# Layer 0 `below` compares shared out to the Pool engine, with its score-row handshakes, adjacency loads and the DIRECT schedule rearranged

A Trainium2 kernel in raw Bass, reviewed for correctness before it was run.

## The reference

~~~python
import numpy as np
import jax
import jax.numpy as jnp
def _softmax(x, axis=-1):
    return jax.nn.softmax(x, axis=axis)
def _gelu(x):
    return jax.nn.gelu(x, approximate=True)
def _silu(x):
    return jax.nn.silu(x)
def _sigmoid(x):
    return jax.nn.sigmoid(x)
def _layernorm(x, axis=-1, eps=1e-05):
    m = jnp.mean(x, axis=axis, keepdims=True)
    v = jnp.var(x, axis=axis, keepdims=True)
    return (x - m) / jnp.sqrt(v + eps)
def _scatter_add(tgt, idx, src, axis=0):
    return tgt.at[idx].add(src)
def _segment_sum(src, seg, n):
    return jax.ops.segment_sum(src, seg, n)
kernel_name = 'mk_adj_resnorm_d2_adj_r2_dfec11'
def setup_inputs(seed: int=0):
    np.random.seed(seed)
    _w = jnp.asarray
    def _rec_inputs():
        import jax
        import jax.numpy as jnp
        _gk = jax.random.key(seed)
        x = -0.000929 + 1 * jax.random.normal(jax.random.fold_in(_gk, 1), (4096, 128), jnp.float32)
        _a = jax.random.bernoulli(jax.random.fold_in(_gk, 2), 0.000976562, (4096, 4096))
        _a = jnp.logical_or(_a, jnp.swapaxes(_a, -1, -2))
        _a = jnp.logical_or(_a, jnp.eye(4096, dtype=bool))
        adj = _a.astype(jnp.int32)
        return (x, adj)
    x, adj = _rec_inputs()
    def _L0_gnn_setup():
        import jax, jax.numpy as jnp
        import numpy as np
        NEG_INF = -9000000000000000.0
        ALPHA = 0.2
        key = jax.random.key(seed)
        k1, k2, k3, k4 = jax.random.split(key, 4)
        N, F_IN, H, D = (4096, 128, 4, 32)
        h = jax.random.normal(k1, (N, F_IN), dtype=jnp.float32)
        adj = jax.random.randint(k2, (N, N), 0, 2, dtype=jnp.int32)
        W = jax.random.normal(k3, (F_IN, H * D), dtype=jnp.float32) * (1.0 / np.sqrt(F_IN))
        a = jax.random.normal(k4, (1, H, 2 * D), dtype=jnp.float32)
        return {'h': h, 'adj': adj, 'W': W, 'a': a}
    _L0_gnn_all = _L0_gnn_setup()
    _L0_gnn_in = {k: v for k, v in _L0_gnn_all.items() if k in ('W', 'a')}
    del _L0_gnn_all
    def _L1_gnn_setup():
        import jax, jax.numpy as jnp
        import numpy as np
        EPS = 1e-07
        MAX_NORM = 1.0 - 0.001
        ALPHA = 0.2
        NEG_INF = -9000000000000000.0
        def _proj(x, max_norm=MAX_NORM):
            norm = jnp.clip(jnp.linalg.norm(x, axis=-1, keepdims=True), EPS)
            return jnp.where(norm > max_norm, x / norm * max_norm, x)
        def _logmap0(x):
            norm = jnp.clip(jnp.linalg.norm(x, axis=-1, keepdims=True), EPS, 1.0 - EPS)
            return jnp.arctanh(norm) * x / norm
        def _expmap0(v):
            norm = jnp.clip(jnp.linalg.norm(v, axis=-1, keepdims=True), EPS)
            return jnp.tanh(norm) * v / norm
        key = jax.random.key(seed)
        k1, k2, k3 = jax.random.split(key, 3)
        N, D = (6144, 128)
        x = jax.random.normal(k1, (N, D), dtype=jnp.float32) * 0.01
        adj = jax.random.randint(k2, (N, N), 0, 2, dtype=jnp.int32)
        a = jax.random.normal(k3, (2 * D, 1), dtype=jnp.float32) * 0.2
        a = _proj(a, 0.9)
        return {'x': x, 'adj': adj, 'a': a}
    _L1_gnn_all = _L1_gnn_setup()
    _L1_gnn_in = {k: v for k, v in _L1_gnn_all.items() if k in ('a',)}
    del _L1_gnn_all
    return {'x': x, 'adj': adj, 'L0_gnn_W': _L0_gnn_in['W'], 'L0_gnn_a': _L0_gnn_in['a'], 'L1_gnn_a': _L1_gnn_in['a']}
def reference(x, adj, L0_gnn_W, L0_gnn_a, L1_gnn_a):
    import jax
    import jax.numpy as jnp
    def _L0_gnn_ref(h, adj, W, a):
        import jax, jax.numpy as jnp
        import numpy as np
        NEG_INF = -9000000000000000.0
        ALPHA = 0.2
        N = h.shape[0]
        H = a.shape[1]
        D = a.shape[2] // 2
        Wh = (h @ W).reshape(N, H, D)
        a_src = a[0, :, :D]
        a_dst = a[0, :, D:]
        s_src = jnp.einsum('nhd,hd->nh', Wh, a_src)
        s_dst = jnp.einsum('nhd,hd->nh', Wh, a_dst)
        e = s_src[:, None, :] + s_dst[None, :, :]
        e = jnp.where(e >= 0, e, ALPHA * e)
        e = jnp.where(adj[:, :, None] > 0, e, NEG_INF)
        attention = jax.nn.softmax(e, axis=1)
        h_prime = jnp.einsum('ijh,jhd->ihd', attention, Wh)
        return jax.nn.elu(h_prime.reshape(N, H * D))
    def _L1_gnn_ref(x, adj, a):
        import jax, jax.numpy as jnp
        import numpy as np
        EPS = 1e-07
        MAX_NORM = 1.0 - 0.001
        ALPHA = 0.2
        NEG_INF = -9000000000000000.0
        def _proj(x, max_norm=MAX_NORM):
            norm = jnp.clip(jnp.linalg.norm(x, axis=-1, keepdims=True), EPS)
            return jnp.where(norm > max_norm, x / norm * max_norm, x)
        def _logmap0(x):
            norm = jnp.clip(jnp.linalg.norm(x, axis=-1, keepdims=True), EPS, 1.0 - EPS)
            return jnp.arctanh(norm) * x / norm
        def _expmap0(v):
            norm = jnp.clip(jnp.linalg.norm(v, axis=-1, keepdims=True), EPS)
            return jnp.tanh(norm) * v / norm
        D = a.shape[0] // 2
        x_tan = _logmap0(x)
        wh1 = x_tan @ a[:D]
        wh2 = x_tan @ a[D:]
        e = jax.nn.leaky_relu(wh1 + wh2.T, ALPHA)
        scores = jnp.where(adj > 0, e, NEG_INF)
        attention = jax.nn.softmax(scores, axis=1)
        x_tan_prime = attention @ x_tan
        return _proj(_expmap0(x_tan_prime))
    x = _layernorm(x + _L0_gnn_ref(x, adj, L0_gnn_W, L0_gnn_a), axis=-1)
    x = _layernorm(x + _L1_gnn_ref(x, adj, L1_gnn_a), axis=-1)
    return x
_drawn_inputs = setup_inputs
def setup_inputs(seed=0):
    import zlib
    import numpy as np
    out = dict(_drawn_inputs(seed))
    spreads = {}
    factors = {}
    for name, (base, spread) in spreads.items():
        noise = np.random.default_rng([zlib.crc32(name.encode()), seed]).standard_normal(out[name].shape)
        drawn = base * np.exp(spread * noise) if base else spread * noise
        out[name] = jnp.asarray(drawn.astype(out[name].dtype))
    for name, factor in factors.items():
        out[name] = (out[name] * factor).astype(out[name].dtype)
    return out
~~~

## The kernel before

This version passed the check below.

Parts that the change does not touch are left out, as marked.

~~~python
import concourse.bass as bass
from concourse import mybir
from contextlib import ExitStack
F32, BF16, FP8, I32, U8, U16 = (mybir.dt.float32, mybir.dt.bfloat16, mybir.dt.float8e4, mybir.dt.int32, mybir.dt.uint8,
                                mybir.dt.uint16)
ALU = mybir.AluOpType
ACT = mybir.ActivationFunctionType
AXX = mybir.AxisListType.X
P = 128
SLOPE = 0.2
NEG_INF = 9.0e15
EPS = 1e-7
MAX_NORM = 1.0 - 0.001
LN_EPS = 1e-5
BANK = 512
PARTS = 3
TWO = 0x40
BOTH_SIGNS = float(0x8080)
ONE_TO_TWO = 8.0 / 7.0
LARGEST_SCORE = (40.0, 75.0)
LEAST_SCORE = (40.0, 100.0)
LARGEST_VARIANCE = 1e30
class Chain:
    def __init__(self, engine, semaphore):
        self.engine, self.semaphore, self.count = engine, semaphore, 0
    def post(self, instruction):
        self.count += 1
        instruction.then_inc(self.semaphore, 1)
        return self.count
    def need(self, count):
        self.engine.wait_ge(self.semaphore, count)
    def __call__(self, instruction):
        self.need(self.post(instruction))
def newton_root(step, root, square, scratch):
    e = step.engine
    step(e.tensor_scalar(root, root, 1e-30, None, ALU.max))
    step(e.reciprocal(scratch, root))
    step(e.tensor_tensor(scratch, scratch, square, ALU.mult))
    step(e.tensor_tensor(root, root, scratch, ALU.add))
    step(e.tensor_scalar(root, root, 0.5, None, ALU.mult))
def over(ap, tiles, width):
    return ap.rearrange("p (t o) -> p t o", o=1).broadcast_to([P, tiles, width])
def two_layer_gat(nc, x, adj, W, a0, a1, out):
    N, F = x.shape
    H, D = a0.shape[1], a0.shape[2] // 2
    T = N // P
    PAIRS = N // (2 * P)
    x_rows = x.rearrange("(q p r) f -> p q (r f)", p=P, r=2)
    out_rows = out.rearrange("(q p r) f -> p q (r f)", p=P, r=2)
    adj_blocks = adj.rearrange("(q p r) n -> p q r n", p=P, r=2)
    def paired(ap):
        return ap.rearrange("p (q r) f -> p q (r f)", r=2)
    CT = 8
    C = CT * P
    NC = T // CT
    JU = 4
    UH = T // JU
    U = H * UH
    NB = CT // 2
    SLOTS, ABOVE_SLOTS = 6, 2
    K0 = D + 1
    K1 = F + 1
    W0 = 2 * PARTS * K0
    ON_ACT = [who == "A" for who in
              "VAVAAVAA" "AVAVAAVA" "AVAVAAVA" "AVAVAAVA"
              "AVAAVAAA" "AVAAVAAA" "AVAAVAAA" "AVAAVAAA"
              "AVAAVAAA" "AVAAVAAA" "AVAAVAAA" "AVAAVAAA"
              "AVAAVAAA" "AVAAVAAA" "AVAAVAAA" "AAAAVAAA"]
    DIRECT = [how == "D" for how in
              "DDDDDDDD" "DD-D----" "DD-D----" "DD-D----"
              "DD------" "DD------" "DD------" "DD------"
              "DD------" "DD------" "DD------" "DD------"
              "DD-DD-D-" "DD-DD-D-" "DD-DD-D-" "DD-D-D--"]
    GQ = 8
    QT = PAIRS // GQ
    Q = CT * QT
    QUARTERS = 4
    AHEAD = 4
    LAG = 4
    TAKE_AT = 1
    PIECES_AT = [3, 4, 5, 6, 11, 13]
    def groups_at(c, u):
        first, last = (12, 27) if c == 0 else (6, 27)
        if not first <= u <= last or c + 1 == NC:
            return range(0)
        n, k = last - first + 1, u - first
        return range(k * Q // n, (k + 1) * Q // n)
    RT = 4
    R = RT * P
    NR = T // RT
    GT = 8
    NG = T // GT
    W1 = 2 * PARTS * K1
    CHECKS = 32
    CHECK = N * N // P // 4 // CHECKS
    EARLY = T - CT
    score_rows = nc.dram_tensor("score_rows", (2 * H, N), F32, kind="Internal").ap()
    score_rows1 = nc.dram_tensor("score_rows1", (1, N), F32, kind="Internal").ap()
    general_rows1 = nc.dram_tensor("general_rows1", (1, N), F32, kind="Internal").ap()
    values_kept = nc.dram_tensor("values_kept", (P, T, F), F32, kind="Internal").ap()
    masks_kept = nc.dram_tensor("masks_kept", (NC, P, PAIRS, C // 2), I32, kind="Internal").ap()
    ctx = ExitStack()
    with ctx:
        def sb(name, shape, dt=F32, where=ctx):
            return where.enter_context(nc.sbuf_tensor(name, shape, dt))
        def sem(name):
            return ctx.enter_context(nc.semaphore(name))
        def sems(*names):
            return [sem(n) for n in names]
        ident = sb("ident", [P, P])
        feat = sb("feat", [P, T, F])
        a1_spread = sb("a1_spread", [P, 2, F])
        scores = sb("scores", [P, T, 2 * H])
        var = sb("var", [P, T])
        dots = sb("dots", [P, 2, T])
        flag = sb("flag", [1, 1], I32)
        bank = [ctx.enter_context(nc.psum_tensor(f"bank{i}", [P, BANK], F32)) for i in range(8)]
# ... lines 118 to 127 left out
        masks = sb("masks", [P, 2, T * C], FP8, fast)
        ring = sb("ring", [P, SLOTS + ABOVE_SLOTS, JU * C], FP8, fast)
        adj_tiles = sb("adj_tiles", [P, AHEAD, N], FP8, fast)
        s_rows = sb("s_rows", [P, 2, C], F32, fast)
        ident_b = sb("ident_b", [P, P], BF16, fast)
        evac = sb("evac", [P, CT, 2, K0], F32, fast)
# ... lines 134 to 161 left out
        def three(ap):
            return ap if len(ap.shape) == 3 else ap.rearrange("p (q k) -> p q k", q=PARTS)
        def moving_part(g, side, q):
            if g == 0:
# ... lines 166 to 176 left out
        def of_ring(*shape):
# ... lines 178 to 181 left out
            taken_at[0] = lo + size
            assert taken_at[0] <= (SLOTS + ABOVE_SLOTS) * JU * C // 4
            return ring_f[:, lo:lo + size]
        late_sides = [of_ring(GT, K1).rearrange("p (t k) -> p t k", k=K1) for _ in range(2)]
# ... lines 186 to 200 left out
        CB = len(check_in)
        s_rows1 = s_rows[:, 0, :].rearrange("p (y i) -> p y i", y=2)
        sides_of_run = [[masks[:, y, b * T * R:(b + 1) * T * R] for b in range(2)] for y in range(2)]
        def j_tile(half, k):
            return half.rearrange("p (q i r) -> p q i r", i=C, r=2)[:, k // 2, :, k % 2]
        def j_tile1(half, j):
            return half.rearrange("p (q i r) -> p q i r", i=R, r=2)[:, j // 2, :, j % 2]
        XPARTS = 4
        x_in = sems(*(f"x_in{k}" for k in range(XPARTS)))
        small_in, ident_zero, ident_ready, ones_ready, ident_b_ready = sems(
            "small_in", "ident_zero", "ident_ready", "ones_ready", "ident_b_ready")
        a_spread, dve_steps, proj_ready, weights_ready, transposed, T_copied, projected, taken = sems(
            "a_spread", "dve_steps", "proj_ready", "weights_ready", "transposed", "T_copied", "projected", "taken")
        s_spread, s_first, scores_turned, scores_copied, exp_given, scores_out, values_out = sems(
            "s_spread", "s_first", "scores_turned", "scores_copied", "exp_given", "scores_out", "values_out")
        cast_asked, cast_given, side_done, a1_taken, turned, turned_out, kept = sems(
            "cast_asked", "cast_given", "side_done", "a1_taken", "turned", "turned_out", "kept")
        quarter_in = sems("quarter_in0", "quarter_in1")
        adj_in = sems(*(f"adj_in{k}" for k in range(AHEAD)))
        s_in = sems("s_head_in0", "s_head_in1")
        s_read_act, s_read_dve = sems("s_read_act", "s_read_dve")
        signs_ready, compared, below_ready, unit_ready, unit_done, acc_ready, acc_taken = sems(
            "signs_ready", "compared", "below_ready", "unit_ready", "unit_done", "acc_ready", "acc_taken")
        elu_asked, elu_given = sems("elu_asked", "elu_given")
        roots_asked, roots_given, logs_asked, logs_given, scores1_ready, factors_asked, exp1_given, scores1_out = sems(
            "roots_asked", "roots_given", "logs_asked", "logs_given", "scores1_ready", "factors_asked", "exp1_given",
            "scores1_out")
        cast1_asked, cast1_given, moving1_ready = sems("cast1_asked", "cast1_given", "moving1_ready")
        mask_in = sems("mask_in0", "mask_in1")
        s_run_in = sems("s_run_in0", "s_run_in1")
        signs1_ready, below1_ready, group_ready, tile_ready, pair_taken = sems(
            "signs1_ready", "below1_ready", "group_ready", "tile_ready", "pair_taken")
        check_loaded = sems(*(f"check_loaded{n}" for n in range(CB)))
        check_done, odd_ready, odd_in, flag_ready = sems("check_done", "odd_ready", "odd_in", "flag_ready")
        turn_bank = [bank[4 + i] for i in range(4)]
        class Closing:
            def __init__(self, name, work, result, small, stats, mean_var, inv_std):
                self.work, self.result, self.small, self.stats, self.mean_var = work, result, small, stats, mean_var
                self.inv_std = inv_std
                self.asked, self.given, self.ready = sems(f"{name}_asked", f"{name}_given", f"{name}_ready")
                self.stored = sems(f"{name}_stored0", f"{name}_stored1")
                self.turns, self.answers, self.stores = 0, 0, [0, 0]
            def dve(self, step, v, e, lo=0, hi=RT):
                dve, y, tiles = step.engine, e % 2, hi - lo
                raw2, raw, scratch, norm, gain, big, root = (self.small[:, k, lo:hi] for k in range(7))
                work, result = self.work[:, lo:hi, :], self.result[:, y, lo:hi, :]
                before = self.turns
                self.turns += 3
                step(dve.tensor_tensor(work, v, v, ALU.mult))
                step(dve.reduce_sum(raw2, work, axis=AXX))
                dve.tensor_copy(norm, raw2).then_inc(self.asked, 1)
                dve.wait_ge(self.given, before + 1)
                newton_root(step, raw, raw2, scratch)
                step(dve.tensor_scalar(norm, raw, EPS, None, ALU.max))
# ... lines 255 to 259 left out
                result_at = step.post(last)
                dve.wait_ge(self.given, before + 2)
                step(dve.reciprocal(scratch, norm))
                step(dve.tensor_tensor(gain, gain, scratch, ALU.mult))
# ... lines 264 to 266 left out
                step(dve.reciprocal(scratch, norm))
                step(dve.tensor_scalar(scratch, scratch, MAX_NORM, -1.0, ALU.mult, ALU.add))
                step(dve.tensor_tensor(scratch, scratch, big, ALU.mult))
                step(dve.tensor_scalar(scratch, scratch, 1.0, None, ALU.add))
                step(dve.tensor_tensor(gain, gain, scratch, ALU.mult))
                step(dve.tensor_tensor(work, v, over(gain, tiles, F), ALU.mult))
                step.need(result_at)
                step(dve.tensor_tensor(result, result, work, ALU.add))
                for t in range(tiles):
                    last = dve.bn_stats(self.stats[:, lo + t, 0:6], result[:, t, :])
# ... lines 277 to 279 left out
                step(last)
                dve.tensor_scalar(raw2, self.mean_var[:, lo:hi, 1], LN_EPS, None, ALU.add).then_inc(self.asked, 1)
                dve.wait_ge(self.given, before + 3)
                newton_root(step, root, raw2, scratch)
                step(dve.reciprocal(root, root))
# ... lines 285 to 294 left out
            def store(self, sp, e, lo=0, hi=RT):
                self.stores[e % 2] += 1
                sp.wait_ge(self.ready, sum(self.stores))
                sp.dma_start(out_rows[:, (e * RT + lo) // 2:(e * RT + hi) // 2, :], paired(self.result[:, e % 2, lo:hi, :]))\
                    .then_inc(self.stored[e % 2], 16)
# ... lines 300 to 306 left out
        def logs_ask(step, rows, inv_std, lo, hi, asked):
# ... lines 308 to 314 left out
            dve.tensor_scalar(plus, norm, 1.0, None, ALU.add)
            dve.tensor_scalar(minus, norm, -1.0, 1.0, ALU.mult, ALU.add).then_inc(asked, 1)
            step(dve.reciprocal(scratch, norm))
            step(dve.tensor_tensor(square, norm, norm, ALU.mult))
# ... lines 319 to 361 left out
        fast_closing = Closing("close", inv_std=inv_std, **fast_close)
        def load_quarter(pool, k):
            for q in range(NB):
                pool.dma_start(quarter[:, k % 2, :].rearrange("p (q r n) -> p q r n", r=2, n=C)[:, q, :, :],
                               adj_blocks[:, q, :, k * C:(k + 1) * C]).then_inc(quarter_in[k % 2], 16)
        def load_adj(pool, c, t):
            pool.dma_start(adj_tiles[:, t % AHEAD, :], adj_blocks[:, c * (CT // 2) + t // 2, t % 2, :])\
                .then_inc(adj_in[t % AHEAD], 16)
        def turn_quarter(pe, k):
            pe.wait_ge(quarter_in[k % 2], 16 * NB * (k // 2 + 1))
            src = quarter[:, k % 2, :].rearrange("p (t n) -> p t n", n=C).bitcast(BF16)
            for m in range(CT // 2):
# ... lines 374 to 377 left out
                for b in range(4):
                    for r in range(2):
                        last = pe.transpose(dst[:, (2 * b + r) * P:(2 * b + r + 1) * P],
                                            src[:, 2 * m + r, b * P:(b + 1) * P], ident_b[:, :])
                last.then_inc(turned, 1)
        def take_quarter(act, k, some=range(CT // 2)):
            for m in some:
                n = k * (CT // 2) + m
                act.wait_ge(turned, n + 1)
                dst = masks[:, 0, :].bitcast(U16).rearrange("p (j i) -> p j i", i=C)
                act.activation(dst[:, 4 * k:4 * k + 4, 2 * m * P:(2 * m + 2) * P],
                               turn_bank[n % 4][:, :].bitcast(U16).rearrange("p (j i) -> p j i", i=2 * P),
                               ACT.Copy, bias=BOTH_SIGNS, scale=ONE_TO_TWO).then_inc(turned_out, 1)
        def turn_group(pe, c, q):
            t = q // QT
            if q % QT == 0:
                pe.wait_ge(adj_in[t % AHEAD], 16 * ((c - 1) * (CT // AHEAD) + t // AHEAD + 1))
            pe.wait_ge(turned_out, c * Q + (q - 3))
            dst = turn_bank[q % 4][:, :].bitcast(BF16)
            src = adj_tiles[:, t % AHEAD, :].bitcast(BF16)
            for k in range(GQ):
                j = (q % QT) * GQ + k
                last = pe.transpose(dst[:, k * P:(k + 1) * P], src[:, j * P:(j + 1) * P], ident_b[:, :])
            last.then_inc(turned, 1)
        def take_group(act, c, q):
            t, j = q // QT, (q % QT) * GQ
            act.wait_ge(turned, c * Q + (q + 1))
            dst = masks[:, c % 2, :].bitcast(U16).rearrange("p (j i) -> p j i", i=C)
            act.activation(dst[:, j:j + GQ, t * P:(t + 1) * P],
# ... lines 407 to 415 left out
                                  weight.broadcast_to([P, T, D]), ALU.mult)
                dve.tensor_copy(parts0[b][:, :, D:K0], weight).then_inc(cast_asked, 1)
        def take_high(dve, h):
            for b in range(2):
                dve.wait_ge(cast_given, 4 * h + b + 1)
                dve.tensor_tensor(parts0[b], parts0[b], all_columns[:, :, h, b, 0, :], ALU.subtract).then_inc(cast_asked, 1)
        def take_middle(dve, h):
            for b in range(2):
                dve.wait_ge(cast_given, 4 * h + 2 + b + 1)
                dve.tensor_tensor(all_columns[:, :, h, b, 2, :], parts0[b], all_columns[:, :, h, b, 1, :], ALU.subtract)\
                    .then_inc(side_done, 1)
        def round_part(act, h, q):
            for b in range(2):
                act.wait_ge(cast_asked, 4 * h + 2 * q + b + 1)
                act.activation(all_columns[:, :, h, b, q, :], parts0[b], ACT.Copy).then_inc(cast_given, 1)
        def act_count(c, u):
            return sum(ON_ACT[:c * U + u])
        def dve_count(c, u):
            return c * U + u - act_count(c, u)
        def below_slot(c, u):
            return ring[:, (c * U + u) % SLOTS, :]
        def above_count(c, u):
            return c * U + u - sum(DIRECT[:c * U + u])
        def above_slot(c, u):
            return ring[:, SLOTS + above_count(c, u) % ABOVE_SLOTS, :]
        by_above = [n for n in range(NC * U) if not DIRECT[n]]
        def wait_slot(engine, c, u):
            n = c * U + u - SLOTS
            if n >= 0:
                engine.wait_ge(unit_done, n + 1)
        def wait_above_slot(dve, c, u):
            n = above_count(c, u) - ABOVE_SLOTS
            if n >= 0:
                dve.wait_ge(unit_done, by_above[n] + 1)
        def wait_s(engine, c, u):
            h = u // UH
            if c == 0 and h < 2:
                engine.wait_ge(s_first, 2 * (h + 1))
            else:
                engine.wait_ge(s_in[h % 2], c * 32 + 16 * (h // 2))
        def act_unit(act, c, u):
            h, g = divmod(u, UH)
            if g == 0:
                wait_s(act, c, u)
            if not ON_ACT[c * U + u]:
                return
            wait_slot(act, c, u)
            below = below_slot(c, u)
            for k in range(JU):
                last = act.activation(j_tile(below, k), s_rows[:, h % 2, :], ACT.Sign,
                                      bias=scores[:, g * JU + k, h:h + 1], saturate=False)
            last.then_inc(signs_ready, 1)
            if g == UH - 1:
                act.wait_ge(signs_ready, act_count(c, u + 1))
                act.sem_inc(s_read_act, 1)
        def dve_compare(dve, c, u):
            h, g = divmod(u, UH)
            wait_slot(dve, c, u)
            below = below_slot(c, u).bitcast(U8)
            for k in range(JU):
                j = g * JU + k
                last = dve.tensor_scalar(j_tile(below, k), s_rows[:, h % 2, :], neg_d[:, h, j:j + 1],
                                         float(TWO), ALU.is_lt, ALU.mult)
            last.then_inc(compared, 1)
        def dve_unit(dve, c, u):
            h, g = divmod(u, UH)
            if g == 0:
                wait_s(dve, c, u)
            compare_next = g + 1 < UH and not ON_ACT[c * U + u + 1]
            if compare_next and (c > 0 or h > 0):
                dve_compare(dve, c, u + 1)
            below = below_slot(c, u).bitcast(I32)
            m = masks[:, c % 2, :].bitcast(I32)[:, g * (JU * C // 4):(g + 1) * (JU * C // 4)]
            done = unit_ready if DIRECT[c * U + u] else below_ready
            if c == 0 and h == 0 and g % 2 == 0:
                dve.wait_ge(turned_out, (g // 2 + 1) * (Q // QUARTERS))
            elif c > 0 and u == 0:
                dve.wait_ge(turned_out, (c + 1) * Q)
            if ON_ACT[c * U + u]:
                dve.wait_ge(signs_ready, act_count(c, u + 1))
                dve.scalar_tensor_tensor(out=below, in0=below, scalar=1, in1=m, op0=ALU.logical_shift_right,
                                         op1=ALU.bitwise_and).then_inc(done, 1)
            else:
                dve.wait_ge(compared, dve_count(c, u + 1))
                dve.tensor_tensor(below, below, m, ALU.bitwise_and).then_inc(done, 1)
                if all(ON_ACT[c * U + u + 1:c * U + (h + 1) * UH]):
                    dve.sem_inc(s_read_dve, 1)
            if not DIRECT[c * U + u]:
                dve.wait_ge(below_ready, above_count(c, u + 1))
                wait_above_slot(dve, c, u)
                dve.tensor_tensor(above_slot(c, u).bitcast(I32), m, below, ALU.bitwise_xor).then_inc(unit_ready, 1)
            if compare_next and c == 0 and h == 0:
                dve_compare(dve, c, u + 1)
        def pe_unit(pe, c, u):
            h, g = divmod(u, UH)
            if c == 0 and g == 0:
                pe.wait_ge(side_done, 2 * (h + 1))
            pe.wait_ge(unit_ready, c * U + (u + 1))
            below = below_slot(c, u)
            for t in range(CT):
                b, at = t // 2, (t % 2) * W0
                if g == 0 and t % 2 == 0 and (c > 0 or h > 0):
                    pe.wait_ge(acc_taken, c * (H * NB) + ((h - 1) * NB + b + 1))
                for k in range(JU):
                    j = g * JU + k
                    mine = slice(t * P, (t + 1) * P)
                    of_below = j_tile(below, k)[:, mine]
                    if DIRECT[c * U + u]:
                        of_all = j_tile(masks[:, c % 2, :], j)[:, mine]
                        weighed = ((of_all, 0, PARTS * K0), (of_below, 0, W0))
                    else:
                        weighed = ((j_tile(above_slot(c, u), k)[:, mine], 0, PARTS * K0), (of_below, PARTS * K0, W0))
                    for mask, lo, hi in weighed:
                        first = j == 0 and t % 2 == 0 and mask is weighed[0][0]
                        last = pe.matmul(bank[b][:, at + lo:at + hi], mask, moving[:, j, h, lo:hi],
                                         start=first, stop=(j == T - 1), skip_group_check=True)
                if g == UH - 1 and t % 2 == 1:
                    last.then_inc(acc_ready, 1)
                elif t == CT - 1:
                    last.then_inc(unit_done, 1)
            if g == UH - 1:
                pe.wait_ge(acc_ready, c * (H * NB) + (h + 1) * NB)
                pe.sem_inc(unit_done, 1)
        def take_head(step, c, h):
            dve = step.engine
            for b in range(NB):
                dve.wait_ge(acc_ready, c * (H * NB) + (h * NB + b + 1))
                parts = bank[b][:, 0:2 * W0].rearrange("p (m q k) -> p m k q", q=PARTS, k=K0)
                dve.tensor_reduce(evac[:, 2 * b:2 * b + 2, :, :].rearrange("p t b k -> p (t b) k"), parts, axis=AXX,
                                  op=ALU.add).then_inc(acc_taken, 1)
            dve.wait_ge(acc_taken, c * (H * NB) + (h + 1) * NB)
            mine = slice(c * CT, (c + 1) * CT)
# ... lines 548 to 553 left out
            if h == H - 1:
                last.then_inc(elu_asked, 1)
            else:
                step.post(last)
        def elu_exp(act, c):
            act.wait_ge(elu_asked, c + 1)
            act.activation(work, attended, ACT.Exp).then_inc(elu_given, 1)
        def weigh_group(dve, g):
            sides = early_sides if g < 2 else late_sides
            js = slice(g * GT, (g + 1) * GT)
            for b in range(2):
# ... lines 565 to 598 left out
        def split_group(dve, e, g):
# ... lines 600 to 607 left out
            dve.scalar_tensor_tensor(out=mine, in0=mine, scalar=1, in1=here, op0=ALU.logical_shift_right,
                                     op1=ALU.bitwise_and).then_inc(below1_ready, 1)
            dve.wait_ge(below1_ready, e * NG + (g + 1))
            dve.tensor_tensor(words(above, g * GT, GT), words(above, g * GT, GT), words(below, g * GT, GT),
# ... lines 612 to 619 left out
        def finish_run(step, e, lo=0, hi=RT):
            dve = step.engine
            dve.wait_ge(pair_taken, e * RT + hi)
            mine = slice(e * RT + lo, e * RT + hi)
            dve.wait_ge(exp1_given, 4 if e < EARLY // RT else 8)
            flat = evac1[:, lo:hi, :, :].rearrange("p t b k -> p (t b) k")
            step(dve.tensor_tensor(flat, flat, over(factors1[:, mine, :].rearrange("p t b -> p (t b)"), 2 * (hi - lo), K1),
# ... lines 627 to 636 left out
        def begin_checks(dve):
            dve.memset(seen, 0)
            dve.memset(low_bits.bitcast(U8), 0x3F).then_inc(check_done, 1)
        def late_scores(sp, n):
            lo, hi = (0, EARLY) if n == 0 else (EARLY, T)
# ... lines 642 to 716 left out
        B = N // BANK
        def one(ap):
            return ap.rearrange("p a b -> p (a b)")
        def by_parity(ap):
# ... lines 721 to 723 left out
        class General:
# ... lines 725 to 741 left out
            def wait_loaded(self, engine):
                engine.wait_ge(self.loaded, 32 if self.heads > 1 else 16)
            def dve(self, dve):
                heads, width = self.heads, self.width
                dve.memset(rowwise[:, 3:4], 0.0).then_inc(self.adj_used, 1)
                self.wait_loaded(dve)
                with dve.Fori(0, PAIRS) as iq:
                    for r in range(2):
# ... lines 750 to 754 left out
                        for h in range(heads):
# ... lines 756 to 766 left out
                            dve.wait_ge(self.adj_used, it + 2)
                            dve.tensor_tensor(e_rows[:, :], e_rows[:, :], away[:, :], ALU.add).then_inc(self.chain, 1)
                            dve.wait_ge(self.chain, c + 4)
                            dve.reduce_max(rowwise[:, 0:1], e_rows[:, :], axis=AXX).then_inc(self.chain, 1)
# ... lines 771 to 774 left out
                            for n in range(B):
                                dve.wait_ge(self.turned, q * B + (n + 1))
                                dve.tensor_copy(eT[:, n % 2, :], bank[n % 2][:, :]).then_inc(self.turned_out, 1)
                            dve.wait_ge(self.sums, q + 1)
# ... lines 779 to 788 left out
            def pe(self, pe):
                heads, width = self.heads, self.width
                self.wait_loaded(pe)
                with pe.Fori(0, T) as it:
                    for h in range(heads):
                        q = it * heads + h
                        pe.wait_ge(self.expd, q + 1)
                        def turn(n):
                            for k in range(4):
                                j = 4 * n + k
                                last = pe.transpose(bank[n % 2][:, k * P:(k + 1) * P], e_rows[:, j * P:(j + 1) * P],
                                                    ident[:, :])
                            last.then_inc(self.turned, 1)
                        turn(0)
                        for n in range(B):
# ... lines 804 to 872 left out
        with nc.Block() as block:
            @block.sync
            def _(sp):
                sp.dma_start(proj[:, 0:F], W).then_inc(small_in, 16)
                sp.dma_start(a_row, a0.rearrange("o h e -> o (h e)")).then_inc(small_in, 16)
                sp.dma_start(a1_row, a1.rearrange("f o -> o f")).then_inc(small_in, 16)
                for k in range(XPARTS):
                    some = slice(k * T // XPARTS, (k + 1) * T // XPARTS)
                    sp.dma_start(paired(feat[:, some, :]), x_rows[:, k * PAIRS // XPARTS:(k + 1) * PAIRS // XPARTS, :])\
                        .then_inc(x_in[k], 16)
                sp.wait_ge(scores_copied, 1)
                sp.dma_start(score_rows.rearrange("k (t p) -> t k p", p=P), turned_scores).then_inc(scores_out, 16)
                sp.wait_ge(taken, T // 2)
                sp.dma_start(values_kept, values).then_inc(values_out, 16)
                sp.wait_ge(scores_out, 16)
                def keep(c):
                    sp.wait_ge(turned_out, (c + 1) * Q)
                    sp.dma_start(masks_kept[c].rearrange("p q i -> p (q i)"), masks[:, c % 2, :].bitcast(I32))\
                        .then_inc(kept, 16)
                def load_s(c, h):
                    before = c * H + h - 1
                    sp.wait_ge(s_read_act, before)
                    sp.wait_ge(s_read_dve, before)
                    sp.dma_start(s_rows[:, h % 2, :], score_rows[H + h:H + h + 1, c * C:(c + 1) * C].broadcast_to([P, C]))\
                        .then_inc(s_in[h % 2], 16)
                for c in range(NC):
                    if c > 0:
                        load_s(c, 1)
                    keep(c)
                    load_s(c, 2)
                    load_s(c, 3)
                    if c + 1 < NC:
                        load_s(c + 1, 0)
                sp.wait_ge(kept, 16 * NC)
                sp.wait_ge(unit_done, (NC - 1) * U)
                load_masks(sp, 0)
                late_scores(sp, 0)
                sp.wait_ge(scores1_out, 16)
                sp.wait_ge(s_read_act, (NC - 1) * H + 3)
                sp.wait_ge(s_read_dve, (NC - 1) * H + 3)
                load_s1(sp, 0)
                load_s1(sp, 1)
                sp.wait_ge(unit_done, NC * U)
                load_masks(sp, 1)
                late_scores(sp, 1)
                sp.wait_ge(scores1_out, 32)
                for e in range(2, NR):
                    sp.wait_ge(tile_ready, RT * (e - 1))
                    load_masks(sp, e)
                    load_s1(sp, e)
                    fast_closing.store(sp, e - 2)
                fast_closing.store(sp, NR - 2)
                sp.wait_ge(odd_ready, 1)
                sp.dma_start(odd_row[0:1, :], odd[:, 7:8]).then_inc(odd_in, 16)
                fast_closing.store(sp, NR - 1, 0, RT // 2)
                fast_closing.store(sp, NR - 1, RT // 2, RT)
                fast_closing.all_stored(sp)
                sp.wait_ge(flag_ready, 1)
                with flagged(sp):
                    sp.sem_inc(fast_over, 1)
                    general_sync(sp)
            @block.gpsimd
            def _(pool):
                pool.memset(ones, 1.0).then_inc(ones_ready, 1)
                pool.memset(ident[:, :], 0.0).then_inc(ident_zero, 1)
                pool.wait_ge(ident_zero, 1)
                pool.affine_select(out=ident[:, :], in_=ident[:, :], compare_op=ALU.not_equal, fill=1.0, base=0,
                                   pattern=[[-1, P]], channel_multiplier=1).then_inc(ident_ready, 1)
                pool.wait_ge(ident_ready, 1)
                pool.tensor_copy(ident_b[:, :], ident[:, :]).then_inc(ident_b_ready, 1)
                pool.wait_ge(x_in[XPARTS - 2], 16)
                load_quarter(pool, 0)
                pool.wait_ge(x_in[XPARTS - 1], 16)
                load_quarter(pool, 1)
                for k in range(2, QUARTERS):
                    pool.wait_ge(turned, (k - 1) * (Q // QUARTERS))
                    load_quarter(pool, k)
                for c in range(1, NC):
                    for t in range(CT):
                        if c == 1 and t < AHEAD:
                            pool.wait_ge(turned, (QUARTERS - 1 + t // 2) * (Q // QUARTERS))
                        else:
                            pool.wait_ge(turned, c * Q + (t - AHEAD + 1) * QT)
                        load_adj(pool, c, t)
                pool.wait_ge(unit_done, NC * U)
                for k in range(CHECKS):
                    if k >= CB:
                        pool.wait_ge(check_done, k - CB + 2)
                    if k == 0:
                        pool.wait_ge(kept, 16 * NC)
                        pool.wait_ge(factors_asked, 2)
                    pool.dma_start(check_in[k % CB], kept_flat[k // (CHECKS // NC), :, (k % (CHECKS // NC)) * CHECK:
                                                               (k % (CHECKS // NC) + 1) * CHECK]).then_inc(check_loaded[k % CB], 16)
            @block.tensor
            def _(pe):
                pe.wait_ge(small_in, 48)
                pe.wait_ge(ones_ready, 1)
                pe.matmul(bank[2][:, 0:2 * F], ones[0:1, :], a_row, start=True, stop=True)
                pe.matmul(bank[3][:, 0:2 * F], ones[0:1, :], a1_row, start=True, stop=True).then_inc(a_spread, 1)
                pe.wait_ge(ident_ready, 1)
                pe.wait_ge(ident_b_ready, 1)
                def turn_x(n):
# ... lines 975 to 994 left out
                for n in range(T // 2):
                    if n % 2 == 0 and n // 2 + 1 < T // 4:
                        turn_x(n // 2 + 1)
                    project(n)
# ... lines 999 to 1006 left out
                for k in range(2 * H):
                    last = pe.transpose(bank[k // 4][0:T, (k % 4) * P:(k % 4 + 1) * P], scores[:, :, k], ident[:, :])
                last.then_inc(scores_turned, 1)
                pe.wait_ge(s_first, 4)
                turn_quarter(pe, 0)
                pe.wait_ge(scores_copied, 1)
                for c in range(NC):
                    for u in range(U):
                        if c == 0 and u in (0, 2, 5):
                            turn_quarter(pe, {0: 1, 2: 2, 5: 3}[u])
                        for q in groups_at(c, u):
# ... lines 1018 to 1161 left out
            def _(dve):
# ... lines 1163 to 1175 left out
                for n in range(T // 2):
                    dve.wait_ge(projected, n + 1)
                    two = bank[2 + n % 2][:, 0:2 * (F + 2 * H)].rearrange("p (t k) -> p t k", t=2)
                    dve.tensor_copy(values[:, 2 * n:2 * n + 2, :], two[:, :, 0:F])
                    dve.tensor_copy(scores[:, 2 * n:2 * n + 2, :], two[:, :, F:F + 2 * H]).then_inc(taken, 1)
                dve.wait_ge(taken, T // 2)
                step(dve.tensor_scalar(neg_d[:, :, :].rearrange("p h t -> p t h"), scores[:, :, 0:H], -1.0, None, ALU.mult))
# ... lines 1183 to 1210 left out
                for c in range(NC):
                    for u in range(U):
# ... lines 1213 to 1229 left out
                        if c == NC - 1:
# ... lines 1231 to 1248 left out
                            if u == 25:
                                dve.wait_ge(unit_done, (NC - 1) * U + 2 * UH)
                                weigh_group(dve, 1)
                            if u == 27:
# ... lines 1253 to 1314 left out
_INS = ['x', 'adj', 'L0_gnn_W', 'L0_gnn_a', 'L1_gnn_a']
_OUTS = [((4096, 128), 'float32')]
def kernel(**inputs):
# ... lines 1318 to 1323 left out
    for name in _INS:
        a = _np.ascontiguousarray(inputs[name])
        arrays[f"in_{name}_dram"] = a
        args.append(nc.dram_tensor(f"in_{name}_dram", a.shape, _mybir.dt.from_np(a.dtype), kind="ExternalInput").ap())
    for i, (shape, dtype) in enumerate(_OUTS):
        dt = _mybir.dt.from_np(_np.dtype(dtype))
        args.append(nc.dram_tensor(f"out_{i}_dram", shape, dt, kind="ExternalOutput").ap())
# ... lines 1331 to 1334 left out
~~~

## The change

From the second chunk on, half of the layer 0 units get their score compare from GpSimd. Pool adds the two scores, multiplies by a huge negative constant and lets the uint8 output saturate into a byte mask, which VectorE then ANDs with the adjacency mask. Pool's adjacency loads are interleaved with its compares. A new pair of semaphores tells VectorE when a Pool compare is ready and tells SP when Pool has finished with a score row.

~~~diff
--- before.py
+++ after.py
@@ -16,8 +16,9 @@
 PARTS = 3
 TWO = 0x40
 BOTH_SIGNS = float(0x8080)
 ONE_TO_TWO = 8.0 / 7.0
+FAR = -1e20
 LARGEST_SCORE = (40.0, 75.0)
 LEAST_SCORE = (40.0, 100.0)
 LARGEST_VARIANCE = 1e30
 class Chain:
@@ -60,18 +61,18 @@
     SLOTS, ABOVE_SLOTS = 6, 2
     K0 = D + 1
     K1 = F + 1
     W0 = 2 * PARTS * K0
-    ON_ACT = [who == "A" for who in
-              "VAVAAVAA" "AVAVAAVA" "AVAVAAVA" "AVAVAAVA"
-              "AVAAVAAA" "AVAAVAAA" "AVAAVAAA" "AVAAVAAA"
-              "AVAAVAAA" "AVAAVAAA" "AVAAVAAA" "AVAAVAAA"
-              "AVAAVAAA" "AVAAVAAA" "AVAAVAAA" "AAAAVAAA"]
+    COMPARES = ("VAVAAVAA" "AVAVAAVA" "AVAVAAVA" "AVAVAAVA"
+                "PAPAPAPA" "PAPAPAPA" "PAPAPAPA" "PAPAPAPA"
+                "PAPAPAPA" "PAPAPAPA" "PAPAPAPA" "PAPAPAPA"
+                "PAPAPAPA" "PAPAPAPA" "PAPAPAPA" "PAPAPAPA")
+    ON_ACT, ON_DVE, ON_POOL = ([who == one for who in COMPARES] for one in "AVP")
     DIRECT = [how == "D" for how in
               "DDDDDDDD" "DD-D----" "DD-D----" "DD-D----"
-              "DD------" "DD------" "DD------" "DD------"
-              "DD------" "DD------" "DD------" "DD------"
-              "DD-DD-D-" "DD-DD-D-" "DD-DD-D-" "DD-D-D--"]
+              "D-------" "D-------" "D-------" "D-------"
+              "D-------" "D-------" "D-------" "D-------"
+              "DD-D----" "DD-D----" "DD-D----" "DD-D----"]
     GQ = 8
     QT = PAIRS // GQ
     Q = CT * QT
     QUARTERS = 4
@@ -217,9 +218,9 @@
             "cast_asked", "cast_given", "side_done", "a1_taken", "turned", "turned_out", "kept")
         quarter_in = sems("quarter_in0", "quarter_in1")
         adj_in = sems(*(f"adj_in{k}" for k in range(AHEAD)))
         s_in = sems("s_head_in0", "s_head_in1")
-        s_read_act, s_read_dve = sems("s_read_act", "s_read_dve")
+        s_read_act, s_read_dve, s_read_pool, pool_compared = sems("s_read_act", "s_read_dve", "s_read_pool", "pool_compared")
         signs_ready, compared, below_ready, unit_ready, unit_done, acc_ready, acc_taken = sems(
             "signs_ready", "compared", "below_ready", "unit_ready", "unit_done", "acc_ready", "acc_taken")
         elu_asked, elu_given = sems("elu_asked", "elu_given")
         roots_asked, roots_given, logs_asked, logs_given, scores1_ready, factors_asked, exp1_given, scores1_out = sems(
@@ -430,9 +431,11 @@
                 act.activation(all_columns[:, :, h, b, q, :], parts0[b], ACT.Copy).then_inc(cast_given, 1)
         def act_count(c, u):
             return sum(ON_ACT[:c * U + u])
         def dve_count(c, u):
-            return c * U + u - act_count(c, u)
+            return sum(ON_DVE[:c * U + u])
+        def pool_count(c, u):
+            return sum(ON_POOL[:c * U + u])
         def below_slot(c, u):
             return ring[:, (c * U + u) % SLOTS, :]
         def above_count(c, u):
             return c * U + u - sum(DIRECT[:c * U + u])
@@ -476,13 +479,29 @@
                 j = g * JU + k
                 last = dve.tensor_scalar(j_tile(below, k), s_rows[:, h % 2, :], neg_d[:, h, j:j + 1],
                                          float(TWO), ALU.is_lt, ALU.mult)
             last.then_inc(compared, 1)
+        def pool_unit(pool, c, u):
+            h, g = divmod(u, UH)
+            if g == 0:
+                wait_s(pool, c, u)
+            if ON_POOL[c * U + u]:
+                wait_slot(pool, c, u)
+                below = below_slot(c, u).bitcast(U8)
+                for k in range(JU):
+                    last = pool.tensor_scalar(j_tile(below, k), s_rows[:, h % 2, :], scores[:, g * JU + k, h:h + 1],
+                                              FAR, ALU.add, ALU.mult)
+                last.then_inc(pool_compared, 1)
+            if g == UH - 1:
+                pool.wait_ge(pool_compared, pool_count(c, u + 1))
+                pool.sem_inc(s_read_pool, 1)
         def dve_unit(dve, c, u):
             h, g = divmod(u, UH)
             if g == 0:
                 wait_s(dve, c, u)
-            compare_next = g + 1 < UH and not ON_ACT[c * U + u + 1]
+                if not any(ON_DVE[c * U + u:c * U + (h + 1) * UH]):
+                    dve.sem_inc(s_read_dve, 1)
+            compare_next = g + 1 < UH and ON_DVE[c * U + u + 1]
             if compare_next and (c > 0 or h > 0):
                 dve_compare(dve, c, u + 1)
             below = below_slot(c, u).bitcast(I32)
             m = masks[:, c % 2, :].bitcast(I32)[:, g * (JU * C // 4):(g + 1) * (JU * C // 4)]
@@ -494,12 +513,15 @@
             if ON_ACT[c * U + u]:
                 dve.wait_ge(signs_ready, act_count(c, u + 1))
                 dve.scalar_tensor_tensor(out=below, in0=below, scalar=1, in1=m, op0=ALU.logical_shift_right,
                                          op1=ALU.bitwise_and).then_inc(done, 1)
+            elif ON_POOL[c * U + u]:
+                dve.wait_ge(pool_compared, pool_count(c, u + 1))
+                dve.tensor_tensor(below, below, m, ALU.bitwise_and).then_inc(done, 1)
             else:
                 dve.wait_ge(compared, dve_count(c, u + 1))
                 dve.tensor_tensor(below, below, m, ALU.bitwise_and).then_inc(done, 1)
-                if all(ON_ACT[c * U + u + 1:c * U + (h + 1) * UH]):
+                if not any(ON_DVE[c * U + u + 1:c * U + (h + 1) * UH]):
                     dve.sem_inc(s_read_dve, 1)
             if not DIRECT[c * U + u]:
                 dve.wait_ge(below_ready, above_count(c, u + 1))
                 wait_above_slot(dve, c, u)
@@ -892,8 +914,10 @@
                 def load_s(c, h):
                     before = c * H + h - 1
                     sp.wait_ge(s_read_act, before)
                     sp.wait_ge(s_read_dve, before)
+                    if before > H:
+                        sp.wait_ge(s_read_pool, before - H)
                     sp.dma_start(s_rows[:, h % 2, :], score_rows[H + h:H + h + 1, c * C:(c + 1) * C].broadcast_to([P, C]))\
                         .then_inc(s_in[h % 2], 16)
                 for c in range(NC):
                     if c > 0:
@@ -909,8 +933,9 @@
                 late_scores(sp, 0)
                 sp.wait_ge(scores1_out, 16)
                 sp.wait_ge(s_read_act, (NC - 1) * H + 3)
                 sp.wait_ge(s_read_dve, (NC - 1) * H + 3)
+                sp.wait_ge(s_read_pool, (NC - 2) * H + 3)
                 load_s1(sp, 0)
                 load_s1(sp, 1)
                 sp.wait_ge(unit_done, NC * U)
                 load_masks(sp, 1)
@@ -946,15 +971,27 @@
                 load_quarter(pool, 1)
                 for k in range(2, QUARTERS):
                     pool.wait_ge(turned, (k - 1) * (Q // QUARTERS))
                     load_quarter(pool, k)
+                def load_next(c, t):
+                    if c == 1 and t < AHEAD:
+                        pool.wait_ge(turned, (QUARTERS - 1 + t // 2) * (Q // QUARTERS))
+                    else:
+                        pool.wait_ge(turned, c * Q + (t - AHEAD + 1) * QT)
+                    load_adj(pool, c, t)
+                for t in range(CT):
+                    load_next(1, t)
+                for t in range(AHEAD):
+                    load_next(2, t)
                 for c in range(1, NC):
-                    for t in range(CT):
-                        if c == 1 and t < AHEAD:
-                            pool.wait_ge(turned, (QUARTERS - 1 + t // 2) * (Q // QUARTERS))
-                        else:
-                            pool.wait_ge(turned, c * Q + (t - AHEAD + 1) * QT)
-                        load_adj(pool, c, t)
+                    for u in range(U):
+                        pool_unit(pool, c, u)
+                        for q in groups_at(c, u):
+                            t = q // QT
+                            if q % QT == QT - 1 and t + AHEAD < CT:
+                                load_next(c + 1, t + AHEAD)
+                            elif q % QT == QT - 1 and c + 2 < NC:
+                                load_next(c + 2, t + AHEAD - CT)
                 pool.wait_ge(unit_done, NC * U)
                 for k in range(CHECKS):
                     if k >= CB:
                         pool.wait_ge(check_done, k - CB + 2)
~~~

## The check

The check is the build for the chip, then a run in the instruction-level simulator with its race detector on. The run must end, and the outputs must be finite and agree with the reference within bounds. The ways it can end:

A. it passes
B. a data race: two accesses to the same memory (SBUF, PSUM or DRAM) that nothing orders, a PSUM bank conflict among them
C. a semaphore race: a wait that different increments can meet, or an increment or clear that is not ordered with a wait and can change what the wait sees
D. deadlock or hang: instructions wait on each other for ever, whether the build finds the cycle, the simulator stops, or the run times out
E. NaN or inf turns up in an output or on the way
F. wrong values: finite, but they differ from the reference by more than the check allows
G. a read of memory that was never written or still holds another tile's data, or an access out of bounds
H. the build refuses the kernel: no space, an operand or instruction that the hardware rules do not allow, or a check of the builder such as low-precision accumulation
I. the chip stops the program with an error

## The review, before the run

**Sizes.** T=32, NC=4, U=32, UH=8, SLOTS=6, QT=2 and Q=16. In chunks 1 to 3 the even units are P and the odd units are A.

**Ring slots.** Pool's writes are held by `wait_slot(pool, c, u)`, that is `unit_done >= n-5`, so PE and VectorE have left unit n-6. VectorE reads after `dve.wait_ge(pool_compared, pool_count(c, u + 1))`. Pool is the only incrementer, once per P unit, on the last of its four in-order instructions. Safe.

**Score rows.** `load_s` for head n has `before = n-1`. Pool heads start at index H=4, so `before - H` is the number of Pool heads through n-2, the last user of that buffer. The guard `before > H` skips only cases where no Pool head is involved. The final wait is `(NC - 2) * H + 3` = 11, which covers head 14, the last user of buffer 0. Each Pool head increments once, after waiting for its own compares. Safe.

**`s_read_dve`.** A head without a V unit increments at g==0. A head with V units increments after its last V. That is one per head. Every head still ends in A, so the early return in `act_unit` skips no `s_read_act`.

**Adjacency loads.** Chunk 1 loads 8 tiles and chunk 2 loads tiles 0 to 3 before the Pool loop, the last at turned >= 32, which PE reaches at c=0, u=27. Chunk 2 tiles 4 to 7 and chunk 3 tiles 0 to 3 follow in c=1, and chunk 3 tiles 4 to 7 in c=2. The order and the `adj_in` counts are unchanged. `load_next` at (c,u) waits only for groups PE turns at that same u, and Pool has already delivered its compare for u. PE's first use of a tile issued in that loop comes nine or more units after Pool issues it. No cycle found.

**`scores`.** Pool's read is ordered behind `taken` through the transposes, `scores_copied`, `scores_out` and the `s_in` DMA. Safe.

**Byte encoding.** This is the place that deserves the least trust.
- An edge arrives as fp8 1.0, 0x38. `scale=ONE_TO_TWO` makes it 0x40 and `bias=BOTH_SIGNS` sets bit 7. The mask is 0xC0 (-2.0) for an edge and 0x80 (-0.0) otherwise.
- ACT units: a Sign of -1 is 0xB8. Shifted right by one it is 0x5C, and ANDed with 0xC0 it is 0x40, which is +2.0.
- DVE units: the compare gives 0x40 or 0, so again +2.0 after the AND.
- Pool units: a negative sum times `FAR = -1e20` is a huge positive number. Saturated to U8 it is 0xFF. `dve.tensor_tensor(below, below, m, ALU.bitwise_and)` then gives 0xFF & 0xC0 = 0xC0, which is **-2.0**.

The sign matters. In a DIRECT unit the above columns receive mask plus below: -2·all + 2·below = -2·above. With Pool's byte they receive -2·all - 2·below, so below edges count twice instead of cancelling. In chunks 1 to 3 DIRECT holds unit 0 of every head, which is a P unit.

In the other path the XOR still yields a correct above mask, since 0xC0 ^ 0xC0 = 0. The below columns, however, get -2 from P units and +2 from A units in the same PSUM accumulators. Numerator and denominator are both corrupted for the rows of chunks 1 to 3, three quarters of the layer 0 rows.

If the cast wrapped to 0 instead of saturating, below edges would be treated as above edges, which is also wrong. A correct byte needs bit 6 set and bit 7 clear. No ordinary uint8 conversion of 1e20 yields that, and the AND does not strip the sign bit.

LayerNorm does not hide this, because the mixture of neighbours changes row by row. Signed weights can bring a denominator near zero, so a large value reaching `ACT.Exp` and overflowing is possible. The likelier outcome is finite wrong output.

**Build.** GpSimd touches only SBUF here, respecting the rule on the Trainium skill's PSUM page that GpSimd has no PSUM access. An fp32 input with a `[P, 1]` scalar, an immediate and a strided uint8 output looks ordinary.

Chances: A 8%, B 3%, C 2%, D 3%, E 5%, F 74%, G 1%, H 3%, I 1%.

Forecast: F

## The result

The version produced NaN or inf.

~~~text
NonfiniteError: dt.float32@first_part_set:[[1056, 128], [1, 1024]]_acted has 24 nonfinite elements, 0.018310546875%
~~~

## The repair

A later version passed the same check. Against the failing version:

~~~diff
--- before.py
+++ after.py
@@ -510,19 +510,20 @@
                 dve.wait_ge(turned_out, (g // 2 + 1) * (Q // QUARTERS))
             elif c > 0 and u == 0:
                 dve.wait_ge(turned_out, (c + 1) * Q)
             if ON_ACT[c * U + u]:
                 dve.wait_ge(signs_ready, act_count(c, u + 1))
                 dve.scalar_tensor_tensor(out=below, in0=below, scalar=1, in1=m, op0=ALU.logical_shift_right,
                                          op1=ALU.bitwise_and).then_inc(done, 1)
             elif ON_POOL[c * U + u]:
                 dve.wait_ge(pool_compared, pool_count(c, u + 1))
-                dve.tensor_tensor(below, below, m, ALU.bitwise_and).then_inc(done, 1)
+                dve.scalar_tensor_tensor(out=below, in0=below, scalar=TWO * 0x01010101, in1=m, op0=ALU.bitwise_and,
+                                         op1=ALU.bitwise_and).then_inc(done, 1)
             else:
                 dve.wait_ge(compared, dve_count(c, u + 1))
                 dve.tensor_tensor(below, below, m, ALU.bitwise_and).then_inc(done, 1)
                 if not any(ON_DVE[c * U + u + 1:c * U + (h + 1) * UH]):
                     dve.sem_inc(s_read_dve, 1)
             if not DIRECT[c * U + u]:
                 dve.wait_ge(below_ready, above_count(c, u + 1))
                 wait_above_slot(dve, c, u)
                 dve.tensor_tensor(above_slot(c, u).bitcast(I32), m, below, ALU.bitwise_xor).then_inc(unit_ready, 1)
~~~

## Why

**The fault.** Pool's compare writes bytes in a different encoding from the other two paths, and the AND that follows does not repair it. `pool_unit` computes (row score + scalar score) × `FAR`, with `FAR = -1e20`, into a U8 view. A sum of zero or more gives zero or a negative product, which ends as byte 0. A negative sum gives a huge positive product, taken here to saturate to 0xFF.

The consumer is `dve.tensor_tensor(below, below, m, ALU.bitwise_and)` in the `elif ON_POOL` branch. The mask `m` holds 0xC0 (fp8 -2.0) for an edge and 0x80 (-0.0) for none. So a below edge becomes 0xFF & 0xC0 = 0xC0 = -2.0. The ACT path gives (0xB8 >> 1) & 0xC0 = 0x40 = +2.0. The VectorE path writes `float(TWO)`, which is 0x40, and also gives +2.0.

**What the matmuls then add up.**
- Not DIRECT: `above` is `m` XOR `below`. 0xC0 ^ 0xC0 = 0, so the above half stays right. The below columns receive -2 from P units and +2 from A units in the same accumulators.
- DIRECT (in chunks 1 to 3 this includes unit 0 of every head, a P unit): the above columns should receive -2·all + 2·below = -2·above. They receive -2·all - 2·below, so each below edge counts as -4 instead of 0.

**How this becomes nonfinite.** The accumulators include the softmax denominator, since `K0 = D + 1`. With the right signs its terms do not cancel. With mixed signs they can. The adjacency has about 9 edges a row (4095 × 0.00195 + 1). Chunks 1 to 3 hold 3072 × 4 = 12288 such denominators, so it is likely that some come near zero.

The quotient then grows, and `act.activation(work, attended, ACT.Exp)` overflows fp32 above about 88.7. The message fits that instruction: it names an activation in float32 over 128 × 1024 elements, and `CT` × `F` = 8 × 128 = 1024. The row pitch 1056 equals `T` × `K0` = 32 × 33, which suggests that the tensor named, `first_part`, is storage used earlier for parts of that shape. Its definition is left out.

Chunk 0 has no P in `COMPARES` and an unchanged first row of `DIRECT`, so the first affected `elu_exp` is that of c = 1.

**The repair.** It changes one instruction. `scalar=TWO * 0x01010101` is 0x40404040, and two ANDs keep bit 6 only: 0xFF & 0x40 & 0xC0 = 0x40 for a below edge, and 0 otherwise. All three paths now hand PE the same +2.0.

This cures the cause; it is not a clamp on the Exp. Since `m` carries only bits 6 and 7, the failing and repaired instructions differ only in bit 7. The passing run therefore shows that some Pool bytes had bit 7 set and that bit 6 was a usable answer. Semaphores, `load_next`, `DIRECT` and the score-row waits are unchanged and passed.

**Not settled.** The evidence does not give the chunk, rows or heads of the 24 elements, whether they are inf or NaN, or whether any denominator was exactly zero. The division before the Exp is left out.

## On a chip

By the code, yes: the sign is in the bytes that PE multiplies, so a chip that saturates this cast in the same way would compute wrong attention for chunks 1 to 3 on the fast path. Nothing shown names an error that the chip would raise, and whether the kernel's own flag would then send it to the general path is decided in lines left out. How GpSimd on silicon converts an overflowing float to uint8 is stated by nothing shown.

## The review in hindsight

The review found the exact cause and its line. It worked out 0xFF & 0xC0 = 0xC0, "which is **-2.0**", and said that a correct byte needs bit 6 set and bit 7 clear, which is what the repair makes.

It chose the wrong letter, giving E 5% and F 74%. The step that went wrong is "The likelier outcome is finite wrong output". It came just after the review had noted that signed weights can bring a denominator near zero and overflow `ACT.Exp`.

That step assumed, without counting, that such a near-cancellation would be rare over the whole run. The reference gives about 9 edges a row, and chunks 1 to 3 give 12288 denominators, each a short sum in which signs can mix. `act.activation(work, attended, ACT.Exp)` takes `attended` itself, and values past about 88.7 overflow. A single one is enough to stop the run before outputs are compared.

## What to carry to other kernels

When a second engine takes over producing a mask, write out the exact byte each producer leaves and follow it through the shared AND, XOR and matmul; bits that mean "true" in one encoding can carry a sign in another. When signs go wrong in a softmax denominator, count how many denominators there are and how few terms each has, then look for an exponential or a reciprocal downstream. A sign fault of that kind can show up first as a nonfinite value rather than as a mismatch.
